# A change to a kernel

A Trainium2 kernel in raw Bass. Each change is traced through the code before it is run; then its result is given, and at the end why.

## The inputs

From the reference program:

~~~python
kernel_name = 'mk_gps_d1_gnn_r32_7830a0'
~~~

The reference program's inputs, by name, type and shape:

~~~text
x: float32 [3125, 256]
src: int32 [53125]
dst: int32 [53125]
edge_type_64: int32 [53125]
L0_gnn_query_emb: float32 [256]
L0_gnn_Wq: float32 [256, 256]
L0_gnn_bq: float32 [256]
L0_gnn_Wk: float32 [256, 256]
L0_gnn_bk: float32 [256]
L0_gnn_Wv: float32 [256, 256]
L0_gnn_bv: float32 [256]
L0_gnn_rel_w: float32 [64, 64]
L0_gnn_Wo: float32 [256, 256]
L0_gnn_bo: float32 [256]
L0_gnn_gamma: float32 [256]
L0_gnn_beta: float32 [256]
L0_mix_Wq: float32 [256, 256]
L0_mix_Wkv: float32 [512, 256]
L0_mix_Wproj: float32 [256, 256]
L0_mix_bproj: float32 [256]
L0_ffn_gate_w: float32 [256, 8]
L0_ffn_gate_b: float32 [8]
L0_ffn_W1: float32 [8, 256, 512]
L0_ffn_b1: float32 [8, 512]
L0_ffn_W2: float32 [8, 512, 256]
L0_ffn_b2: float32 [8, 256]
~~~

## The kernel

This version passes the check below. Parts that the changes do not touch are left out, as marked.

~~~python
from contextlib import ExitStack
# ... lines 2 to 7 stand in the diff
AX = mybir.AxisListType
P = 128
N = 3125
C = 256
NT = (N + P - 1) // P
E_REAL = 53125
ET = (E_REAL + P - 1) // P
H, D = 4, 64
NREL = 64
MD = 32
NS = ET + NT - 1
SC = 4
SP_ = NS // SC
G = 4
NG = NS // G
UN = 10
RG = 5
BIG = 1.0e30
EPS = 1.0e-5
# ... lines 27 to 29 left out
class Seq:
    def __init__(self, eng, sem, base=0, per=None):
        self.eng, self.sem, self.base, self.n, self.per = eng, sem, base, 0, per
    def __call__(self, ins):
        ins.then_inc(self.sem, 1)
        self.n += 1
        self.eng.wait_ge(self.sem, self.base + self.n)
    def close(self):
        assert self.per is None or self.n == self.per, (self.n, self.per)
def wait(eng, sem, count):
# ... lines 40 to 59 stand in the diff
            sp.dma_start(WQM[:, :, :], d["m_WqT"].rearrange("(k p) n -> p k n", p=P)).then_inc(s_ld, 16)
            for j, n in enumerate(("g_bq", "g_bk", "g_bv")):
# ... lines 62 to 77 stand in the diff
            v.memset(T["onesr"][:, :], 1.0).then_inc(s_one, 1)
            v.memset(T["zero"][:, :], 0.0).then_inc(s_one, 1)
            v.wait_ge(s_id, 3)
            q(v.tensor_copy(T["iota_f"][:, :], T["iota_i"][:, :]))
            q(v.tensor_copy(T["iota_p"][:, :], T["iota_pi"][:, :]))
# ... lines 83 to 149 stand in the diff
            pe.wait_ge(s_ld, 160)
# ... lines 151 to 182 stand in the diff
def phase_steps(nc, sem, T, d):
    s_ld, s_v, s_io, s_pe, s_cp, s_g, s_st, s_rdy, s_tr, s_ev = (sem("st_" + n) for n in
        ("loads", "vector", "iota", "products", "copied", "gathered", "stored", "ready", "transposed", "evac"))
    EI, rows, DL = T["EI"], T["rows"], T["DL"]
    with nc.Block() as block:
        @block.sync
        def _(sp):
# ... lines 190 to 197 stand in the diff
            pool.iota(T["t_i"][0:1, :], [[1, ET]], base=0, channel_multiplier=0).then_inc(s_io, 1)
            pool.iota(T["s_i"][:, :], [[SP_, SC]], base=0, channel_multiplier=1).then_inc(s_io, 1)
            pool.wait_ge(s_cp, 1)
            for c in range(SC):
                pool.indirect_dma_start(EI[0:SP_, c, :], None, d["edges"], bass.IndirectOffsetOnAxis(ap=T["tI"][0:SP_, c:c + 1], axis=0)).then_inc(s_g, 16)
        @block.vector
        def _(v):
            q = Seq(v, s_v)
            v.wait_ge(s_ld, 16)
# ... lines 207 to 210 left out
            q(v.tensor_copy(T["st"][0:1, :], T["t_i"][0:1, :]))
            v.tensor_tensor(T["st"][0:1, 1:ET], T["st"][0:1, 1:ET], T["hi"][0:1, 0:ET - 1], ALU.add).then_inc(s_rdy, 1)
            q(v.tensor_copy(T["s_f"][:, :], T["s_i"][:, :]))
            v.wait_ge(s_pe, 1)
            for c in range(SC):
                q(v.tensor_scalar(T["junk"][:, :], T["ps_a"][:, 0:ET], T["s_f"][:, c:c + 1], None, ALU.is_le, ALU.add,
                                  accum_out=T["cnt"][:, c:c + 1]))
            q(v.tensor_scalar(T["cnt"][:, :], T["cnt"][:, :], -1.0, None, ALU.add))
            q(v.tensor_tensor(T["bS"][:, :], T["s_f"][:, :], T["cnt"][:, :], ALU.subtract))
# ... lines 220 to 226 stand in the diff
                q(v.tensor_copy(DL[0:R, c, :], EI[0:R, c, 0:P]))
                q(v.tensor_scalar(DL[0:R, c, :], DL[0:R, c, :], T["b128"][0:R, c:c + 1], -1.0, ALU.subtract, ALU.max))
                q(v.tensor_scalar(DL[0:R, c, :], DL[0:R, c, :], float(P), None, ALU.min))
                q(v.tensor_scalar(T["valid"][0:R, c, :], DL[0:R, c, :], 0.0, None, ALU.is_ge))
                q(v.tensor_scalar(T["junk"][0:R, 0:P], DL[0:R, c, :], float(P), None, ALU.is_lt))
                q(v.tensor_tensor(T["valid"][0:R, c, :], T["valid"][0:R, c, :], T["junk"][0:R, 0:P], ALU.mult))
                for nb, pen in ((1, "penf"), (2, "penb")):
                    q(v.tensor_tensor(T[pen][0:R, c, :], EI[0:R, c, 0:P], EI[0:R, c, nb * P:(nb + 1) * P], ALU.not_equal))
                    q(v.tensor_tensor(T[pen][0:R, c, :], T[pen][0:R, c, :], T["valid"][0:R, c, :], ALU.mult))
# ... lines 236 to 242 stand in the diff
            q(v.tensor_copy(T["DC"][:, :], T["ps_b"][:, 0:NS]))
        @block.tensor
        def _(pe):
            pe.wait_ge(s_rdy, 1)
            pe.matmul(T["ps_a"][:, 0:ET], T["onesr"][0:1, :], T["st"][0:1, :], start=True, stop=True).then_inc(s_pe, 1)
            pe.wait_ge(s_v, 12)
            for c in range(SC):
                m = pe.transpose(T["ps_a"][0:1, c * SP_:(c + 1) * SP_], T["bS"][0:SP_, c:c + 1], T["ident"][0:SP_, 0:SP_])
# ... lines 251 to 264 left out
def feed_indices(a, T, ixs, s_ix, s_used):
    def group(j, u):
        g = UN * j + u
        wait(a, s_used, g - RG + 1)
        a.copy(ixs[:, u % RG, :], T["SRC"][:, bass.ds(g * G, G)]).then_inc(s_ix, 1)
    each_group(a, group)
def gather_rows(pool, table, ixs, rows, s_ix, s_g):
    def group(j, u):
        pool.wait_ge(s_ix, UN * j + u + 1)
        pool.nop(nofuse=True)
        for k in range(G):
            c0 = ((u % RG) * G + k) * C
            pool.indirect_dma_start(rows[:, c0:c0 + C], None, table,
                                    bass.IndirectOffsetOnAxis(ap=ixs[:, u % RG, k:k + 1], axis=0)).then_inc(s_g[u % RG][k], 16)
# ... lines 279 to 281 left out
def phase_scores(nc, sem, T, d):
    s_bc = [sem(f"sc_rows{h}") for h in range(2)]
    s_g = [[sem(f"sc_gathered{h}{k}") for k in range(G)] for h in range(RG)]
    s_ix, s_oh, s_q, s_ku, s_pr, s_done, s_ld, s_rel = (sem("sc_" + n) for n in
        ("indices", "onehots", "products", "modified", "multiplied", "reduced", "loads", "relations"))
    with nc.Block() as block:
        @block.sync
        def _(sp):
            sp.dma_start(T["rel"][:, :], d["g_rel_w"]).then_inc(s_ld, 16)
            def group(j, u):
                g, h = UN * j + u, u % 2
                wait(sp, s_oh, 2 * g - 2)
                sp.dma_start(T["dlb"][:, h, :], d["dl_rows"][bass.ds(g * G, G), :].rearrange("s e -> (s e)").unsqueeze(0).broadcast_to([P, G * P])).then_inc(s_bc[h], 16)
                sp.dma_start(T["tyb"][:, h, :], d["ty_rows"][bass.ds(g * G, G), :].rearrange("s e -> (s e)").unsqueeze(0).broadcast_to([NREL, G * P])).then_inc(s_bc[h], 16)
            each_group(sp, group)
        @block.scalar
        def _(a):
            feed_indices(a, T, T["ixs"], s_ix, s_ku)
        @block.gpsimd
        def _(pool):
# ... lines 302 to 352 stand in the diff
    R, B = SP_, SC * H
    ST, SX, F, penL, LR, E4, CR = (T[n] for n in ("ST", "SX", "F", "penL", "LR", "E4", "CR"))
    S4 = T["S"][:, :].rearrange("p (c s h) -> p c h s", c=SC, h=H)
    def flat(t):
        return t[0:R, :, :].rearrange("p b e -> p (b e)")
    def by_head(pen):
        return pen[0:R, :, :].unsqueeze(2).broadcast_to([R, SC, H, P])
    with nc.Block() as block:
        @block.tensor
        def _(pe):
# ... lines 363 to 366 left out
            for w in range(2):
# ... lines 368 to 371 left out
                m.then_inc(s_e, 1)
# ... lines 373 to 376 left out
            pe.wait_ge(s_x, 1)
# ... lines 378 to 382 left out
        def _(a):
            a.wait_ge(s_in, 1)
            a.activation(ST[0:R, :, :], ST[0:R, :, :], ACT.Exp).then_inc(s_x, 1)
        @block.vector
        def _(v):
# ... lines 388 to 392 left out
            def direction(w, src, out, pen, edge, end, order):
# ... lines 394 to 398 left out
                v.tensor_copy(LR[0:R, 1, :].rearrange("p (c h) -> p c h", h=H),
                              T["rp"][0:R, :].unsqueeze(2).broadcast_to([R, SC, H])).then_inc(s_lr, 1)
                v.wait_ge(s_e, w + 1)
                q(v.tensor_copy(T["E2"][0:H, :, :], T["ps_e"][0:H, :, 0:NS]))
                if w == 0:
                    q(v.tensor_tensor_scan(E4[0:H, :], T["E2"][0:H, 1, :], T["E2"][0:H, 0, :], -BIG, ALU.add, ALU.max))
                    q(v.memset(CR[0:H, 0:1], -BIG))
                    v.tensor_copy(CR[0:H, 1:NS], E4[0:H, 0:NS - 1]).then_inc(s_c, 1)
                else:
                    q(v.tensor_tensor_scan(E4[0:H, ::-1], T["E2"][0:H, 1, ::-1], T["E2"][0:H, 0, ::-1], -BIG, ALU.add, ALU.max))
                    q(v.memset(CR[0:H, NS - 1:NS], -BIG))
                    v.tensor_copy(CR[0:H, 0:NS - 1], E4[0:H, 1:NS]).then_inc(s_c, 1)
# ... lines 411 to 417 left out
            v.tensor_tensor(flat(ST), flat(ST), flat(SX), ALU.subtract).then_inc(s_in, 1)
# ... lines 419 to 421 left out
def phase_aggregate(nc, sem, T, d):
    s_g = [[sem(f"ag_gathered{h}{k}") for k in range(G)] for h in range(RG)]
    s_ix, s_oh, s_w, s_o, s_acc = (sem("ag_" + n) for n in ("indices", "onehots", "weighted", "products", "added"))
    A = C + H
    with nc.Block() as block:
# ... lines 427 to 433 left out
        def _(pe):
            def group(j, u):
                g, h = UN * j + u, u % 2
                pe.wait_ge(s_oh, (g + 1) * G)
                pe.wait_ge(s_w, g + 1)
                wait(pe, s_acc, (g - 1) * G + 1)
                for k in range(G):
# ... lines 441 to 443 left out
                    pe.matmul(o[:, C:A], lhs, T["S"][:, bass.ds((g * G + k) * H, H)], start=True, stop=True).then_inc(s_o, 1)
            each_group(pe, group)
        @block.vector
        def _(v):
            v.memset(T["ACC"][:, :], 0.0).then_inc(s_acc, 1)
            def weigh(j, u):
                g, h = UN * j + u, u % 2
                wait(v, s_o, (g - 1) * G)
                for k in range(G):
                    v.tensor_scalar(T["PM"][:, h, k, :], T["iota_f"][:, :], T["DC"][:, bass.ds(g * G + k, 1)], None, ALU.is_equal).then_inc(s_oh, 1)
                for k in range(G):
                    v.wait_ge(s_g[u % RG][k], landed(j, u))
                v.tensor_tensor(T["WV"][:, h, :].rearrange("p (x d) -> p x d", d=D),
                                T["VG"][:, (u % RG) * G * C:(u % RG + 1) * G * C].rearrange("p (x d) -> p x d", d=D),
# ... lines 458 to 468 stand in the diff
                weigh(0, u)
                add(0, u - 1)
            with v.Fori(1, NG // UN, 1) as j:
                weigh(j, 0)
                add(j - 1, UN - 1)
                for u in range(1, UN):
                    weigh(j, u)
                    add(j, u - 1)
            add(NG // UN - 1, UN - 1)
def phase_combine(nc, sem, T, d):
    s_ld, s_w, s_vt, s_i, s_v, s_c, s_pe, s_ct, s_m, s_a, s_t, s_tc, s_y, s_q, s_sq, s_g, s_xf, s_nd, s_ra, s_gl = (sem("cb_" + n) for n in
        ("loads", "weights", "v_rows", "iota", "vector", "context", "context_turned", "context_copied", "mix_matrix", "scalar",
         "turned", "turned_copied", "rows", "mixed", "variance", "gates", "normed", "denominators", "reciprocals", "logits"))
    A = C + H
    X, rstd, nmr, QT, ACC, Y = (T[n] for n in ("X", "rstd", "nmr", "QT", "ACC", "Y"))
    CH = [(n0, min(512, NT * P - n0)) for n0 in range(0, NT * P, 512)]
    with nc.Block() as block:
        @block.sync
        def _(sp):
            sp.dma_start(T["Wo"][:, :, :], d["g_Wo"].rearrange("(k p) n -> p k n", p=P)).then_inc(s_ld, 16)
            sp.dma_start(T["WP"][:, :, :], d["m_WprojT"].rearrange("(k p) n -> p k n", p=P)).then_inc(s_ld, 16)
            sp.dma_start(T["GW"][:, :, :], d["f_gate_w"].rearrange("(k p) n -> p k n", p=P)).then_inc(s_ld, 16)
            for j, n in enumerate(("g_bo", "m_bproj")):
                sp.dma_start(T["brow2"][0:1, j * C:(j + 1) * C], d[n].rearrange("(a n) -> a n", a=1)).then_inc(s_ld, 16)
            sp.dma_start(T["gbrow"][0:1, :], d["f_gate_b"].rearrange("(a n) -> a n", a=1)).then_inc(s_ld, 16)
            for n in ("gamma", "beta"):
                sp.dma_start(T[n][:, :], d["g_" + n].rearrange("(a n) -> a n", a=1).broadcast_to([P, C])).then_inc(s_ld, 16)
            def rows(i):
                wait(sp, s_vt, i)
                sp.dma_start(T["Vt"][:, :], d["vtab"][bass.ds(i * P, P), :]).then_inc(s_w, 16)
# ... lines 499 to 502 left out
        def _(pool):
            pool.iota(T["bd_o"][:, :], [[0, P]], base=0, channel_multiplier=1).then_inc(s_i, 1)
            pool.iota(T["rank_i"][:, :], [[-1, NEXP]], base=NEXP, channel_multiplier=0).then_inc(s_i, 1)
            pool.iota(T["bd_e"][:, :], [[1, P]], base=0, channel_multiplier=0).then_inc(s_i, 1)
        @block.vector
        def _(v):
# ... lines 509 to 514 left out
            for a in range(2):
                q(v.tensor_scalar(T["KS"][:, a, :], T["BD"][:, :], T["CTX"][:, a, P:P + 1], None, ALU.mult))
                v.tensor_tensor(T["CB"][:, a, :], T["CTX"][:, a, 0:P], T["BD"][:, :], ALU.mult).then_inc(s_c, 1)
# ... lines 518 to 521 left out
            for j, (a, n0, w) in enumerate([(a, n0, w) for a in range(2) for n0, w in CH]):
                v.wait_ge(s_nd, j + 1)
                wait(v, s_ra, j)
                q(v.tensor_scalar(T["dv"][:, 0:w], T["ps_d"][:, j % 2, 0:w], 1e-6, None, ALU.max))
                q(v.reciprocal(T["dv"][:, 0:w], T["dv"][:, 0:w]))
                v.tensor_tensor(QT[:, a, n0:n0 + w], QT[:, a, n0:n0 + w], T["dv"][:, 0:w], ALU.mult).then_inc(s_ra, 1)
            n0 = q.n
# ... lines 529 to 534 left out
            def head(i):
                q = Seq(v, s_v, i * 11 + n0, 11)
                acc = ACC[:, bass.ds(i * A, A)]
# ... lines 538 to 545 left out
                v.tensor_tensor(m3, m3, T["dn"][:, :].unsqueeze(2).broadcast_to([P, H, D]), ALU.mult).then_inc(s_vt, 1)
# ... lines 547 to 552 left out
                v.tensor_tensor(x, x, T["ps_y"][:, C:2 * C], ALU.add).then_inc(s_q, 1)
# ... lines 554 to 558 left out
            def inverse_deviation(k):
                mv = T["mv2"][:, :].rearrange("p (t a) -> p t a", a=2)
                v.tensor_scalar(rstd[:, :], mv[:, :, 1], EPS, None, ALU.add).then_inc(s_sq, 1)
                v.wait_ge(s_a, k)
# ... lines 563 to 582 left out
            def last(i):
                v.wait_ge(s_t, i + NT)
                v.tensor_scalar(T["xn2"][:, :], X[:, bass.ds(i, 1), :].rearrange("p a c -> p (a c)"), rstd[:, bass.ds(i, 1)], nmr[:, bass.ds(i, 1)],
                                ALU.mult, ALU.add).then_inc(s_xf, 1)
# ... lines 587 to 634 left out
        def _(pe):
# ... lines 636 to 648 left out
            def head(i):
                pe.wait_ge(s_vt, i + 1)
                pe.transpose(T["ps_t2"][:, 0, :], T["msg"][:, 0:P], T["ident"][:, :])
                pe.transpose(T["ps_t2"][:, 1, :], T["msg"][:, P:C], T["ident"][:, :]).then_inc(s_t, 1)
                pe.wait_ge(s_tc, 2 * i + 2)
                wait(pe, s_q, i)
# ... lines 655 to 659 left out
                pe.matmul(T["ps_y"][:, C:2 * C], T["onesr"][0:1, :], T["brow2"][0:1, C:2 * C], start=False, stop=True).then_inc(s_y, 1)
# ... lines 661 to 663 left out
            def gates(i):
                pe.wait_ge(s_xf, i + 1)
                pe.transpose(T["ps_t2"][:, 0, :], T["xn2"][:, 0:P], T["ident"][:, :])
                pe.transpose(T["ps_t2"][:, 1, :], T["xn2"][:, P:C], T["ident"][:, :]).then_inc(s_t, 1)
                pe.wait_ge(s_tc, 2 * NT + 2 * i + 2)
                wait(pe, s_g, i)
                for k in range(2):
                    pe.matmul(T["ps_y"][:, 0:NEXP], T["mT"][:, k, :], T["GW"][:, k, :], start=(k == 0), stop=False)
                pe.matmul(T["ps_y"][:, 0:NEXP], T["onesr"][0:1, :], T["gbrow"][0:1, :], start=False, stop=True).then_inc(s_gl, 1)
# ... lines 673 to 676 left out
def phase_experts(nc, sem, T, d):
    s_w = [sem(f"ex_weights{h}") for h in range(2)]
    s_b, s_h, s_hg, s_y, s_acc, s_ct, s_cc, s_o = (sem("ex_" + n) for n in
# ... lines 680 to 683 left out
    X, XF = T["X"], T["XF"]
    with nc.Block() as block:
        @block.sync
        def _(sp):
# ... lines 688 to 695 left out
            for t in range(NT):
                r = min(P, N - t * P)
                sp.dma_start(d["out"][t * P:t * P + r, :], X[0:r, t, :]).then_inc(s_o, 16)
            sp.wait_ge(s_o, 16 * NT)
        @block.tensor
        def _(pe):
            pe.wait_ge(s_b, 16)
            for t in range(NT):
                if t:
                    pe.wait_ge(s_cc, t)
                pe.transpose(T["ps_w"][0:NEXP, 0:P], T["CW"][:, t, :], T["ident"][:, :]).then_inc(s_ct, 1)
# ... lines 707 to 736 left out
        def _(a):
            for t in range(NT):
                a.wait_ge(s_ct, t + 1)
                a.copy(T["cT"][0:NEXP, :], T["ps_w"][0:NEXP, 0:P]).then_inc(s_cc, 1)
            for e in range(NEXP):
                a.wait_ge(s_w[e % 2], 48 * (e // 2 + 1))
                def chunk(j):
                    g = e * NCH + j
                    a.wait_ge(s_y, g * TC + NT)
                    for m in range(HC):
                        a.wait_ge(s_h, g * HC + m + 1)
                        a.activation(T["HT"][:, m, :].rearrange("p (w n) -> p w n", w=2), T["ps_h"][:, m % 2, :, 0:CW_ // 2], ACT.Gelu,
                                     bias=T["b1"][:, e % 2, m:m + 1]).then_inc(s_hg, 1)
# ... lines 750 to 753 left out
        def _(v):
            for t in range(NT):
                v.wait_ge(s_y, t + 1)
                v.tensor_tensor(X[:, t, :], X[:, t, :], T["ps_o2"][:, 0, 0:C], ALU.add).then_inc(s_acc, 1)
            for e in range(NEXP):
                with v.Fori(0, NCH, 1) as j:
                    for t in range(TC):
                        n = (e * NCH + j) * TC + t
                        v.wait_ge(s_y, n + 1 + NT)
                        v.wait_ge(s_acc, n + NT)
                        x = X[:, bass.ds(j * TC + t, 1), :].rearrange("p a c -> p (a c)")
                        v.scalar_tensor_tensor(out=x, in0=T["ps_o2"][:, t % 2, 0:C], scalar=T["CW"][:, bass.ds(j * TC + t, 1), e:e + 1].rearrange("p a b -> p (a b)"),
                                               in1=x, op0=ALU.mult, op1=ALU.add).then_inc(s_acc, 1)
DRAM_IN = ["x", "edges", "g_query", "g_Wq", "g_bq", "g_Wk", "g_bk", "g_Wv", "g_bv", "g_rel_w", "g_Wo", "g_bo", "g_gamma",
           "g_beta", "m_WqT", "m_WkvT", "m_WprojT", "m_bproj", "f_gate_w", "f_gate_b", "f_W1", "f_b1", "f_W2", "f_b2"]
# ... lines 769 to 776 stand in the diff
        T = {}
        def sbuf(stack, spec):
            for n, (shape, dt) in spec.items():
                T[n] = stack.enter_context(nc.sbuf_tensor(n, list(shape), dt))
        def psum(stack, spec):
            for n, (shape, dt) in spec.items():
                T[n] = stack.enter_context(nc.psum_tensor(n, list(shape), dt))
        sbuf(ctx, {"X": ((P, NT, C), F32), "rstd": ((P, NT), F32), "nmr": ((P, NT), F32), "QT": ((P, 2, NT * P), F32),
                   "CTX": ((P, 2, P + 1), F32), "iota_f": ((P, P), F32), "iota_p": ((P, 1), F32), "ident": ((P, P), F32),
# ... lines 786 to 813 stand in the diff
            with ExitStack() as ph:
                sbuf(ph, {"ST": ((P, SC * H, P), F32), "SX": ((P, SC * H, P), F32), "F": ((P, SC * H, P), F32),
                          "penL": ((P, SC * H, P), F32), "LR": ((P, 2, SC * H), F32), "rp": ((P, SC), F32),
                          "E2": ((H, 2, NS), F32), "E4": ((H, NS), F32), "CR": ((H, NS), F32), "inj": ((P, SC * H), F32)})
                psum(ph, {"ps_s": ((P, SC, 512), F32), "ps_e": ((P, 2, 512), F32), "ps_c2": ((P, SC * H), F32)})
                phase_softmax_weights(nc, sem, T, d)
            with ExitStack() as ph:
                sbuf(ph, {"VG": ((P, RG * G * C), F32), "WV": ((P, 2, G * C), F32), "PM": ((P, 2, G, P), F32), "ixv": ((P, RG, G), I32)})
                psum(ph, {"ps_o": ((P, 2 * G, 512), F32)})
                phase_aggregate(nc, sem, T, d)
            if dbg == "S":
                s_o = sem("s_o")
                with nc.Block() as block:
                    @block.sync
                    def _(sp):
                        sp.dma_start(d["out_S"], T["S"][:, :]).then_inc(s_o, 16)
                        sp.dma_start(d["out_A"], T["ACC"][:, :]).then_inc(s_o, 16)
# ... lines 831 to 833 left out
        with ExitStack() as ph:
# ... lines 835 to 843 left out
            phase_combine(nc, sem, T, d)
        with ExitStack() as ph:
# ... lines 846 to 848 left out
            phase_experts(nc, sem, T, d)
# ... lines 850 to 883 left out
~~~

## The check

Each version is built for the chip and then run in the instruction-level simulator with its race detector on. The run must end, and the outputs must be finite and agree with the reference within bounds. A version can fail by a data race, a semaphore race, a deadlock, NaN or inf, wrong values, a read of memory that it has not written, or a refusal by the build. The simulator fills memory that was never written with NaN and refuses most reads of bytes that still belong to an earlier tile.

## Change 1, to the kernel above

~~~diff
--- before.py
+++ after.py
@@ -2,6 +2,7 @@
 import concourse.bass as bass
 from concourse import mybir
 F32 = mybir.dt.float32
+BF16 = mybir.dt.bfloat16
 I32 = mybir.dt.int32
 ALU = mybir.AluOpType
 ACT = mybir.ActivationFunctionType
@@ -40,20 +41,30 @@
     if isinstance(count, int) and count <= 0:
         return
     eng.wait_ge(sem, count)
+def each_tile(eng, body):
+    body(0, 0)
+    with eng.Fori(0, (NT - 1) // 2, 1) as j:
+        body(2 * j + 1, 1)
+        body(2 * j + 2, 0)
+def load_values(nc, engine, ap, high):
+    return nc.values_load_multi_w_load_instructions(ap, engines=(engine,), min_val=0, max_val=high,
+                                                    skip_runtime_bounds_check_because="the step list holds node blocks only")[1]
 def phase_project(nc, sem, T, d):
-    s_ld, s_x, s_v, s_a, s_t, s_tc, s_mm = (sem(n) for n in
-        ("pj_loads", "pj_x", "pj_vector", "pj_scalar", "pj_transposed", "pj_xnT", "pj_products"))
-    s_id, s_one, s_kv, s_ctx, s_e, s_sq, s_xn, s_kvb, s_k, s_mn, s_ev = (sem(n) for n in
-        ("pj_iota", "pj_const", "pj_kv_stored", "pj_context", "pj_exp", "pj_sqrt", "pj_xn", "pj_kv_ready", "pj_k", "pj_min", "pj_evac"))
+    s_ld, s_x, s_id, s_one, s_v, s_sq, s_a, s_p = (sem("pj_" + n) for n in
+        ("loads", "x", "iota", "constants", "vector", "variance", "deviation", "pool"))
+    s_xn, s_t, s_tc, s_mm, s_r, s_e, s_vb, s_k, s_qf, s_q3, s_kvb, s_ctx = (sem("pj_" + n) for n in
+        ("normed", "turned", "turned_copied", "products", "negative_part", "exp", "v_copied", "evacuated", "q_ready", "q_split",
+         "kv_ready", "context"))
+    s_kv = [sem(f"pj_kv_stored{h}") for h in range(2)]
     X, W, WQM, rstd, nmr = T["X"], T["W"], T["WQM"], T["rstd"], T["nmr"]
-    stats, xnb, xnT, kvb, mn, ex, kb, vb = (T[n] for n in ("stats", "xnb", "xnT", "kvb", "mn", "ex", "kb", "vb"))
-    ps_t, ps_n, ps_q, ps_c = T["ps_t"], T["ps_n"], T["ps_q"], T["ps_c"]
-    NLOAD = 8 + 4 + 1
+    xnb, xnT, kvb, ex, kb, vb, qf = (T[n] for n in ("xnb", "xnT", "kvb", "ex", "kb", "vb", "qf"))
+    ps_t, ps_n, ps_c = T["ps_t"], T["ps_n"], T["ps_c"]
+    XQ = 5
     with nc.Block() as block:
         @block.sync
         def _(sp):
-            for t in range(0, NT, 5):
-                sp.dma_start(X[:, t:t + 5, :], d["x"][t * P:(t + 5) * P, :].rearrange("(t p) c -> p t c", p=P)).then_inc(s_x, 16)
+            for t in range(0, NT, NT // XQ):
+                sp.dma_start(X[:, t:t + NT // XQ, :], d["x"][t * P:(t + NT // XQ) * P, :].rearrange("(t p) c -> p t c", p=P)).then_inc(s_x, 16)
             for j, n in enumerate(("g_Wq", "g_Wk", "g_Wv")):
                 sp.dma_start(W[:, :, j * C:(j + 1) * C], d[n].rearrange("(k p) n -> p k n", p=P)).then_inc(s_ld, 16)
             sp.dma_start(W[:, :, 3 * C:5 * C], d["m_WkvT"].rearrange("(k p) n -> p k n", p=P)).then_inc(s_ld, 16)
@@ -62,16 +73,35 @@
                 sp.dma_start(T["brow"][0:1, j * C:(j + 1) * C], d[n].rearrange("(a n) -> a n", a=1)).then_inc(s_ld, 16)
             for k in range(2):
                 sp.dma_start(T["qe"][:, k:k + 1], d["g_query"][k * P:(k + 1) * P].rearrange("(p a) -> p a", a=1)).then_inc(s_ld, 16)
-            with sp.Fori(0, NT, 1) as i:
+            def store(i, h):
                 sp.wait_ge(s_kvb, 2 * i + 2)
-                sp.dma_start(d["ktab"][bass.ds(i * P, P), :], kvb[:, 0:C]).then_inc(s_kv, 16)
-                sp.dma_start(d["vtab"][bass.ds(i * P, P), :], kvb[:, C:2 * C]).then_inc(s_kv, 16)
-            sp.wait_ge(s_kv, 32 * NT)
+                sp.dma_start(d["ktab"][bass.ds(i * P, P), :], kvb[:, h, 0:C]).then_inc(s_kv[h], 16)
+                sp.dma_start(d["vtab"][bass.ds(i * P, P), :], kvb[:, h, C:2 * C]).then_inc(s_kv[h], 16)
+            each_tile(sp, store)
+            for h in range(2):
+                sp.wait_ge(s_kv[h], 32 * ((NT + 1 - h) // 2))
         @block.gpsimd
         def _(pool):
             pool.iota(T["iota_i"][:, :], [[1, P]], base=0, channel_multiplier=0).then_inc(s_id, 1)
             pool.iota(T["iota_pi"][:, :], [[1, 1]], base=0, channel_multiplier=1).then_inc(s_id, 1)
             pool.iota(T["node_i"][:, :], [[P, NT]], base=0, channel_multiplier=1).then_inc(s_id, 1)
+            def split(i, h):
+                q = Seq(pool, s_p, 4 * i, 4)
+                def part(n):
+                    return T["Q3"][:, bass.ds(i * 3 * C + n * C, C)]
+                pool.wait_ge(s_qf, i + 1)
+                pool.nop(nofuse=True)
+                q(pool.tensor_copy(part(0), qf[:, h, :]))
+                pool.nop(nofuse=True)
+                q(pool.tensor_tensor(qf[:, h, :], qf[:, h, :], part(0), ALU.subtract))
+                pool.nop(nofuse=True)
+                q(pool.tensor_copy(part(1), qf[:, h, :]))
+                pool.nop(nofuse=True)
+                q(pool.tensor_tensor(qf[:, h, :], qf[:, h, :], part(1), ALU.subtract))
+                q.close()
+                pool.nop(nofuse=True)
+                pool.tensor_copy(part(2), qf[:, h, :]).then_inc(s_q3, 1)
+            each_tile(pool, split)
         @block.vector
         def _(v):
             q = Seq(v, s_v)
@@ -83,67 +113,95 @@
             q(v.tensor_copy(T["mask"][:, :], T["node_i"][:, :]))
             q(v.tensor_scalar(T["mask"][:, :], T["mask"][:, :], float(N), None, ALU.is_lt))
             v.tensor_scalar(T["ident"][:, :], T["iota_f"][:, :], T["iota_p"][:, 0:1], None, ALU.is_equal).then_inc(s_one, 1)
+            v.wait_ge(s_ld, 16 * 10)
+            q(v.tensor_scalar(T["qe"][:, :], T["qe"][:, :], 0.1, None, ALU.mult))
+            v.wait_ge(s_one, 3)
+            for k in range(2):
+                v.tensor_scalar(T["qbc"][:, k, :], T["onesr"][:, :], T["qe"][:, k:k + 1], None, ALU.mult).then_inc(s_sq, 1)
             for t in range(NT):
-                if t % 5 == 0:
-                    v.wait_ge(s_x, 80)
-                q(v.bn_stats(stats[:, 0:6], X[:, t, :]))
-                q(v.bn_aggr(T["mv"][:, t, :], stats[:, 0:6]))
-            q(v.tensor_scalar(rstd[:, :], T["mv"][:, :, 1], EPS, None, ALU.add))
-            v.engine_nop().then_inc(s_sq, 1)
+                if t == 0:
+                    v.wait_ge(s_x, 16 * XQ)
+                v.bn_stats(T["stats"][:, t, :], X[:, t, :]).then_inc(s_v, 1)
+                q.n += 1
+            for t in range(NT):
+                v.wait_ge(s_v, q.n - NT + t + 1)
+                v.bn_aggr(T["mv"][:, t, :], T["stats"][:, t, :]).then_inc(s_v, 1)
+            q.n += NT
+            v.wait_ge(s_v, q.n)
+            v.tensor_scalar(rstd[:, :], T["mv"][:, :, 1], EPS, None, ALU.add).then_inc(s_sq, 1)
+            v.wait_ge(s_mm, 1)
+            q(v.tensor_copy(T["bias"][:, 0:512], ps_n[:, 0, 0, :]))
+            q(v.tensor_copy(T["bias"][:, 512:768], ps_n[:, 0, 1, 0:256]))
+            q(v.tensor_scalar(T["bias"][:, 0:C], T["bias"][:, 0:C], 0.125, None, ALU.mult))
             v.wait_ge(s_a, 1)
             q(v.reciprocal(rstd[:, :], rstd[:, :]))
             q(v.tensor_tensor(nmr[:, :], T["mv"][:, :, 0], rstd[:, :], ALU.mult))
             q(v.tensor_scalar(nmr[:, :], nmr[:, :], -1.0, None, ALU.mult))
-            v.wait_ge(s_ld, 16 * 10)
-            q(v.tensor_scalar(T["qe"][:, :], T["qe"][:, :], 0.1, None, ALU.mult))
-            v.wait_ge(s_one, 3)
-            for k in range(2):
-                q(v.tensor_scalar(T["qbc"][:, k, :], T["onesr"][:, :], T["qe"][:, k:k + 1], None, ALU.mult))
-            v.engine_nop().then_inc(s_sq, 1)
-            v.wait_ge(s_mm, 1)
-            q(v.tensor_copy(T["bias"][:, 0:512], ps_n[:, 0, :]))
-            q(v.tensor_copy(T["bias"][:, 512:768], ps_n[:, 1, 0:256]))
-            q(v.tensor_scalar(T["bias"][:, 0:C], T["bias"][:, 0:C], 0.125, None, ALU.mult))
-            n0 = q.n
-            v.memset(T["vb"][:, :, :], 0.0).then_inc(s_v, 1)
-            n0 += 1
-            def tile(i):
-                q = Seq(v, s_v, i * 3 + n0, 3)
-                wait(v, s_t, i)
-                v.tensor_scalar(xnb[:, :], X[:, bass.ds(i, 1), :].rearrange("p a c -> p (a c)"), rstd[:, bass.ds(i, 1)],
+            for h in range(2):
+                q(v.tensor_copy(vb[:, h, :, P:P + 1], T["onesr"][:, 0:2].unsqueeze(2)))
+            def normalise(i, h):
+                wait(v, s_t, i - 1)
+                v.tensor_scalar(xnb[:, h, :], X[:, bass.ds(i, 1), :].rearrange("p a c -> p (a c)"), rstd[:, bass.ds(i, 1)],
                                 nmr[:, bass.ds(i, 1)], ALU.mult, ALU.add).then_inc(s_xn, 1)
+            def evacuate(i, h):
                 v.wait_ge(s_mm, i + 2)
-                v.scalar_tensor_tensor(out=T["QN"][:, bass.ds(i * C, C)], in0=ps_n[:, 0, 0:C], scalar=0.125,
-                                       in1=T["bias"][:, 0:C], op0=ALU.mult, op1=ALU.add).then_inc(s_ev, 1)
-                wait(v, s_kv, i * 32)
-                v.tensor_tensor(kvb[:, 0:C], ps_n[:, 0, C:2 * C], T["bias"][:, C:2 * C], ALU.add).then_inc(s_kvb, 1)
-                v.tensor_tensor(kvb[:, C:2 * C], ps_n[:, 1, 0:C], T["bias"][:, 2 * C:3 * C], ALU.add).then_inc(s_kvb, 1)
-                wait(v, s_e, i)
-                v.tensor_scalar(mn[:, 0:C], ps_n[:, 1, C:2 * C], 0.0, None, ALU.min).then_inc(s_mn, 1)
-                v.tensor_scalar(mn[:, C:2 * C], ps_q[:, 0:C], 0.0, None, ALU.min).then_inc(s_mn, 1)
-                wait(v, s_ctx, i)
-                q(v.tensor_copy(vb[:, :, 0:P], ps_n[:, 2, 0:C].rearrange("p (a c) -> p a c", a=2)))
+                wait(v, s_q3, i - 1)
+                v.scalar_tensor_tensor(out=qf[:, h, :], in0=ps_n[:, h, 0, 0:C], scalar=0.125,
+                                       in1=T["bias"][:, 0:C], op0=ALU.mult, op1=ALU.add).then_inc(s_qf, 1)
+                if not isinstance(i, int) or i >= 2:
+                    v.wait_ge(s_kv[h], (i - h) * 16)
+                v.tensor_tensor(kvb[:, h, 0:C], ps_n[:, h, 0, C:2 * C], T["bias"][:, C:2 * C], ALU.add).then_inc(s_kvb, 1)
                 v.wait_ge(s_e, i + 1)
-                q(v.scalar_tensor_tensor(out=kb[:, :], in0=ps_n[:, 1, C:2 * C], scalar=0.0, in1=ex[:, 0:C], op0=ALU.max, op1=ALU.add))
-                q(v.scalar_tensor_tensor(out=T["QT"][:, :, bass.ds(i * P, P)], in0=ps_q[:, 0:C].rearrange("p (a c) -> p a c", a=2),
-                                         scalar=0.0, in1=ex[:, C:2 * C].rearrange("p (a c) -> p a c", a=2), op0=ALU.max, op1=ALU.add))
-                q.close()
-                v.tensor_copy(vb[:, :, P:P + 1], T["mask"][:, bass.ds(i, 1)].unsqueeze(1).broadcast_to([P, 2, 1])).then_inc(s_k, 1)
-            tile(0)
-            with v.Fori(1, NT, 1) as i:
-                tile(i)
+                v.tensor_tensor(kvb[:, h, C:2 * C], ps_n[:, h, 1, 0:C], T["bias"][:, 2 * C:3 * C], ALU.add).then_inc(s_kvb, 1)
+                v.scalar_tensor_tensor(out=T["QT"][:, :, bass.ds(i * P, P)], in0=ps_n[:, h, 2, C:2 * C].rearrange("p (a c) -> p a c", a=2),
+                                       scalar=0.0, in1=ex[:, h, C:2 * C].rearrange("p (a c) -> p a c", a=2), op0=ALU.max, op1=ALU.add).then_inc(s_v, 1)
+                wait(v, s_ctx, i - 1)
+                v.scalar_tensor_tensor(out=kb[:, h, :], in0=ps_n[:, h, 1, C:2 * C], scalar=0.0, in1=ex[:, h, 0:C], op0=ALU.max,
+                                       op1=ALU.add).then_inc(s_v, 1)
+                v.wait_ge(s_v, q.n + 2 * i + 2)
+                v.tensor_scalar(kb[:, h, :], kb[:, h, :], T["mask"][:, bass.ds(i, 1)], None, ALU.mult).then_inc(s_k, 1)
+            normalise(0, 0)
+            normalise(1, 1)
+            evacuate(0, 0)
+            with v.Fori(0, (NT - 3) // 2, 1) as j:
+                normalise(2 * j + 2, 0)
+                evacuate(2 * j + 1, 1)
+                normalise(2 * j + 3, 1)
+                evacuate(2 * j + 2, 0)
+            normalise(NT - 1, 0)
+            evacuate(NT - 2, 1)
+            evacuate(NT - 1, 0)
             v.wait_ge(s_ctx, NT + 1)
-            q = Seq(v, s_v, n0 + 3 * NT)
-            q(v.tensor_copy(T["CTX"][:, :, :], ps_c[:, :, :]))
+            v.tensor_copy(T["CTX"][:, :, :], ps_c[:, :, :]).then_inc(s_v, 1)
         @block.scalar
         def _(a):
-            a.wait_ge(s_sq, 1)
+            a.wait_ge(s_sq, 3)
             a.activation(rstd[:, :], rstd[:, :], ACT.Sqrt).then_inc(s_a, 1)
-            with a.Fori(0, NT, 1) as i:
+            def copy_turned(i, h):
                 a.wait_ge(s_t, i + 1)
-                a.copy(xnT[:, :, :], ps_t[:, :, :]).then_inc(s_tc, 1)
-                a.wait_ge(s_mn, 2 * i + 2)
-                a.activation(ex[:, :], mn[:, :], ACT.Exp).then_inc(s_e, 1)
+                wait(a, s_mm, i)
+                a.copy(xnT[:, h, :, :], ps_t[:, :, :]).then_inc(s_tc, 1)
+            def parts(i, h):
+                a.wait_ge(s_mm, i + 2)
+                wait(a, s_k, i - 1)
+                a.activation(ex[:, h, 0:C], ps_n[:, h, 1, C:2 * C], ACT.Relu, scale=-1.0).then_inc(s_r, 1)
+                a.activation(ex[:, h, C:2 * C], ps_n[:, h, 2, C:2 * C], ACT.Relu, scale=-1.0).then_inc(s_r, 1)
+                wait(a, s_ctx, i - 1)
+                a.copy(vb[:, h, :, 0:P], ps_n[:, h, 2, 0:C].rearrange("p (a c) -> p a c", a=2)).then_inc(s_vb, 1)
+                a.wait_ge(s_r, 2 * i + 2)
+                a.wait_ge(s_vb, i + 1)
+                a.activation(ex[:, h, :], ex[:, h, :], ACT.Exp, scale=-1.0).then_inc(s_e, 1)
+            copy_turned(0, 0)
+            copy_turned(1, 1)
+            parts(0, 0)
+            with a.Fori(0, (NT - 3) // 2, 1) as j:
+                copy_turned(2 * j + 2, 0)
+                parts(2 * j + 1, 1)
+                copy_turned(2 * j + 3, 1)
+                parts(2 * j + 2, 0)
+            copy_turned(NT - 1, 0)
+            parts(NT - 2, 1)
+            parts(NT - 1, 0)
         @block.tensor
         def _(pe):
             pe.wait_ge(s_one, 3)
@@ -151,32 +209,51 @@
             pe.wait_ge(s_sq, 2)
             for b, (c0, c1) in enumerate(((0, 512), (512, 768))):
                 for k in range(2):
-                    pe.matmul(ps_n[:, b, 0:c1 - c0], T["qbc"][:, k, :], W[:, k, c0:c1], start=(k == 0), stop=False)
-                m = pe.matmul(ps_n[:, b, 0:c1 - c0], T["onesr"][0:1, :], T["brow"][0:1, c0:c1], start=False, stop=True)
+                    pe.matmul(ps_n[:, 0, b, 0:c1 - c0], T["qbc"][:, k, :], W[:, k, c0:c1], start=(k == 0), stop=False)
+                m = pe.matmul(ps_n[:, 0, b, 0:c1 - c0], T["onesr"][0:1, :], T["brow"][0:1, c0:c1], start=False, stop=True)
             m.then_inc(s_mm, 1)
             for a in range(2):
                 pe.matmul(ps_c[:, a, :], T["zero"][:, 0:P], T["zero"][:, 0:P + 1], start=True, stop=False, skip_group_check=True)
-            def tile(i):
+            def turn(i, h):
                 pe.wait_ge(s_xn, i + 1)
-                pe.transpose(ps_t[:, 0, :], xnb[:, 0:P], T["ident"][:, :])
-                pe.transpose(ps_t[:, 1, :], xnb[:, P:C], T["ident"][:, :]).then_inc(s_t, 1)
+                wait(pe, s_tc, i)
+                pe.transpose(ps_t[:, 0, :], xnb[:, h, 0:P], T["ident"][:, :])
+                pe.transpose(ps_t[:, 1, :], xnb[:, h, P:C], T["ident"][:, :]).then_inc(s_t, 1)
+            def project(i, h):
                 pe.wait_ge(s_tc, i + 1)
-                wait(pe, s_k, i)
+                wait(pe, s_k, i - 1)
+                wait(pe, s_vb, i - 1)
                 for b, (c0, c1) in enumerate(((0, 512), (512, 1024), (1024, 1280))):
                     for k in range(2):
-                        pe.matmul(ps_n[:, b, 0:c1 - c0], xnT[:, k, :], W[:, k, c0:c1], start=(k == 0), stop=(k == 1))
+                        pe.matmul(ps_n[:, h, b, 0:c1 - c0], xnT[:, h, k, :], W[:, k, c0:c1], start=(k == 0), stop=(k == 1))
                 for o in range(2):
                     for k in range(2):
-                        m = pe.matmul(ps_q[:, o * P:(o + 1) * P], WQM[:, k, o * P:(o + 1) * P], xnT[:, k, :],
-                                      start=(k == 0), stop=(k == 1))
+                        m = pe.matmul(ps_n[:, h, 2, C + o * P:C + (o + 1) * P], WQM[:, k, o * P:(o + 1) * P], xnT[:, h, k, :],
+                                      start=(k == 0), stop=(k == 1), skip_group_check=True)
                 m.then_inc(s_mm, 1)
+            def context(i, h):
                 pe.wait_ge(s_k, i + 1)
+                pe.wait_ge(s_vb, i + 1)
                 for a in range(2):
-                    m = pe.matmul(ps_c[:, a, :], kb[:, a * P:(a + 1) * P], vb[:, a, :], start=False, stop=False, skip_group_check=True)
+                    m = pe.matmul(ps_c[:, a, :], kb[:, h, a * P:(a + 1) * P], vb[:, h, a, :], start=False, stop=False, skip_group_check=True)
                 m.then_inc(s_ctx, 1)
-            tile(0)
-            with pe.Fori(1, NT, 1) as i:
-                tile(i)
+            pe.wait_ge(s_v, 5 + 2 * NT + 3)
+            turn(0, 0)
+            turn(1, 1)
+            project(0, 0)
+            with pe.Fori(0, (NT - 3) // 2, 1) as j:
+                turn(2 * j + 2, 0)
+                project(2 * j + 1, 1)
+                context(2 * j, 0)
+                turn(2 * j + 3, 1)
+                project(2 * j + 2, 0)
+                context(2 * j + 1, 1)
+            turn(NT - 1, 0)
+            project(NT - 2, 1)
+            context(NT - 3, 0)
+            project(NT - 1, 0)
+            context(NT - 2, 1)
+            context(NT - 1, 0)
             for a in range(2):
                 m = pe.matmul(ps_c[:, a, :], T["zero"][:, 0:P], T["zero"][:, 0:P + 1], start=False, stop=True, skip_group_check=True)
             m.then_inc(s_ctx, 1)
@@ -190,8 +267,8 @@
             sp.dma_start(T["last_i"][0:1, :], d["edges"][:, P - 1:P].rearrange("t a -> a t"), allow_slow_non_contiguous=True).then_inc(s_ld, 16)
             sp.wait_ge(s_rdy, 2)
             for c in range(SC):
-                sp.dma_start(d["dl_rows"][c * SP_:(c + 1) * SP_, :], DL[0:SP_, c, :]).then_inc(s_st, 16)
-                sp.dma_start(d["ty_rows"][c * SP_:(c + 1) * SP_, :], rows[0:SP_, c, :]).then_inc(s_st, 16)
+                sp.dma_start(d["dl_rows"][c * SP_:(c + 1) * SP_, :], rows[0:SP_, 0, c, :]).then_inc(s_st, 16)
+                sp.dma_start(d["ty_rows"][c * SP_:(c + 1) * SP_, :], rows[0:SP_, 1, c, :]).then_inc(s_st, 16)
             sp.wait_ge(s_st, 2 * SC * 16)
         @block.gpsimd
         def _(pool):
@@ -220,7 +297,8 @@
             v.tensor_copy(T["tI"][:, :], T["cnt"][:, :]).then_inc(s_cp, 1)
             q(v.tensor_scalar(T["b128"][:, :], T["bS"][:, :], float(P), None, ALU.mult))
             v.wait_ge(s_pe, 2)
-            q(v.tensor_copy(T["bRow"][0:1, :], T["ps_a"][0:1, 0:NS]))
+            q(v.tensor_scalar(T["qRow"][0:1, :], T["ps_a"][0:1, 0:NS], float(3 * C), None, ALU.mult))
+            q(v.tensor_scalar(T["aRow"][0:1, :], T["ps_a"][0:1, 0:NS], float(C + H), None, ALU.mult))
             v.wait_ge(s_g, 16 * SC)
             R = SP_
             for c in range(SC):
@@ -236,7 +314,8 @@
                     q(v.tensor_scalar(T[pen][0:R, c, :], T[pen][0:R, c, :], -BIG, None, ALU.mult))
                 q(v.tensor_scalar(T["valid"][0:R, c, :], T["valid"][0:R, c, :], -1.0, BIG, ALU.add, ALU.mult))
                 q(v.tensor_copy(T["srow"][0:R, c, :], EI[0:R, c, 3 * P:4 * P]))
-                q(v.tensor_copy(rows[0:R, c, :], EI[0:R, c, 4 * P:5 * P]))
+                q(v.tensor_copy(rows[0:R, 1, c, :], EI[0:R, c, 4 * P:5 * P]))
+                q(v.tensor_copy(rows[0:R, 0, c, :], DL[0:R, c, :]))
             v.engine_nop().then_inc(s_rdy, 1)
             v.wait_ge(s_pe, 3)
             q(v.tensor_copy(T["SRC"][:, :], T["ps_a"][:, 0:NS]))
@@ -302,51 +381,78 @@
             gather_rows(pool, d["ktab"], T["ixs"], T["KG"], s_ix, s_g)
         @block.tensor
         def _(pe):
-            pe.wait_ge(s_rel, 1)
+            pe.wait_ge(s_rel, 6)
             def group(j, u):
                 g, h = UN * j + u, u % 2
                 pe.wait_ge(s_oh, 2 * g + 2)
                 wait(pe, s_pr, g - 1)
+                at = load_values(nc, mybir.EngineType.PE, T["qRow"][0:1, bass.ds(g * G, G)], (NT - 1) * 3 * C)
                 for k in range(G):
-                    b = pe.value_load(T["bRow"][0:1, bass.ds(g * G + k, 1)], min_val=0, max_val=NT - 1)
-                    pe.matmul(T["ps_qe"][:, h, k, :], T["PT"][:, h, k * P:(k + 1) * P], T["QN"][:, bass.ds(b * C, C)], start=True, stop=True)
-                    m = pe.matmul(T["ps_u"][:, h, k, :], T["OT"][:, h, k * P:(k + 1) * P], T["rel"][:, :], start=True, stop=True)
+                    for n in range(3):
+                        pe.matmul(T["ps_qe"][:, h, k, :], T["PT"][:, h, k * P:(k + 1) * P], T["Q3"][:, bass.ds(at[k] + n * C, C)],
+                                  start=(n == 0), stop=(n == 2))
+                    for n in range(3):
+                        m = pe.matmul(T["ps_u"][:, h, k, :], T["OT"][:, h, k * P:(k + 1) * P], T["rel3"][:, n, :],
+                                      start=(n == 0), stop=(n == 2))
                 m.then_inc(s_q, 1)
             each_group(pe, group)
         @block.vector
         def _(v):
             v.wait_ge(s_ld, 16)
-            v.tensor_scalar(T["rel"][:, :], T["rel"][:, :], 0.2, None, ALU.mult).then_inc(s_rel, 1)
+            q = Seq(v, s_rel)
+            q(v.tensor_scalar(T["rel"][:, :], T["rel"][:, :], 0.2, None, ALU.mult))
+            q(v.tensor_copy(T["rel3"][:, 0, :], T["rel"][:, :]))
+            q(v.tensor_tensor(T["rel"][:, :], T["rel"][:, :], T["rel3"][:, 0, :], ALU.subtract))
+            q(v.tensor_copy(T["rel3"][:, 1, :], T["rel"][:, :]))
+            q(v.tensor_tensor(T["rel"][:, :], T["rel"][:, :], T["rel3"][:, 1, :], ALU.subtract))
+            q(v.tensor_copy(T["rel3"][:, 2, :], T["rel"][:, :]))
             def onehots(j, u):
                 g, h = UN * j + u, u % 2
                 v.wait_ge(s_bc[h], 32 * (j * (UN // 2) + u // 2 + 1))
                 wait(v, s_q, g - 1)
                 v.tensor_scalar(T["PT"][:, h, :], T["dlb"][:, h, :], T["iota_p"][:, 0:1], None, ALU.is_equal).then_inc(s_oh, 1)
                 v.tensor_scalar(T["OT"][:, h, :], T["tyb"][:, h, :], T["iota_p"][0:NREL, 0:1], None, ALU.is_equal).then_inc(s_oh, 1)
-            def finish(j, u):
+            def modify(j, u):
                 g, h = UN * j + u, u % 2
                 for k in range(G):
                     v.wait_ge(s_g[u % RG][k], landed(j, u))
                 v.wait_ge(s_q, g + 1)
-                wait(v, s_done, g)
+                wait(v, s_done, g - 1)
                 KG = T["KG"][:, (u % RG) * G * C:(u % RG + 1) * G * C]
-                v.tensor_tensor(T["KU"][:, :].rearrange("p (s h d) -> p s h d", s=G, h=H), KG.rearrange("p (s h d) -> p s h d", s=G, h=H),
+                v.tensor_tensor(T["KU"][:, h, :].rearrange("p (s h d) -> p s h d", s=G, h=H), KG.rearrange("p (s h d) -> p s h d", s=G, h=H),
                                 T["ps_u"][:, h, :, :].unsqueeze(2).broadcast_to([P, G, H, D]), ALU.add).then_inc(s_ku, 1)
+            def multiply(j, u):
+                g, h = UN * j + u, u % 2
                 v.wait_ge(s_ku, g + 1)
-                v.tensor_tensor(T["KU"][:, :], T["KU"][:, :], T["ps_qe"][:, h, :, :].rearrange("p s c -> p (s c)"), ALU.mult).then_inc(s_pr, 1)
+                v.tensor_tensor(T["KU"][:, h, :], T["KU"][:, h, :], T["ps_qe"][:, h, :, :].rearrange("p s c -> p (s c)"), ALU.mult).then_inc(s_pr, 1)
+            def reduce(j, u):
+                g, h = UN * j + u, u % 2
                 v.wait_ge(s_pr, g + 1)
-                v.tensor_reduce(T["S"][:, bass.ds(g * G * H, G * H)], T["KU"][:, :].rearrange("p (x d) -> p x d", d=D), AX.X, ALU.add).then_inc(s_done, 1)
+                v.tensor_reduce(T["S"][:, bass.ds(g * G * H, G * H)], T["KU"][:, h, :].rearrange("p (x d) -> p x d", d=D), AX.X, ALU.add).then_inc(s_done, 1)
+            def ahead(j, u):
+                return (j, u - 1) if u else (j - 1, UN - 1)
             onehots(0, 0)
-            for u in range(1, UN):
+            onehots(0, 1)
+            modify(0, 0)
+            for u in range(2, UN):
+                multiply(0, u - 2)
                 onehots(0, u)
-                finish(0, u - 1)
+                modify(0, u - 1)
+                reduce(0, u - 2)
             with v.Fori(1, NG // UN, 1) as j:
-                onehots(j, 0)
-                finish(j - 1, UN - 1)
-                for u in range(1, UN):
+                for u in range(UN):
+                    one = ahead(j, u)
+                    two = ahead(*one)
+                    multiply(*two)
                     onehots(j, u)
-                    finish(j, u - 1)
-            finish(NG // UN - 1, UN - 1)
+                    modify(*one)
+                    reduce(*two)
+            last = NG // UN - 1
+            multiply(last, UN - 2)
+            modify(last, UN - 1)
+            reduce(last, UN - 2)
+            multiply(last, UN - 1)
+            reduce(last, UN - 1)
 def phase_softmax_weights(nc, sem, T, d):
     s_v, s_pe, s_in, s_lr, s_e, s_c, s_x, s_ev = (sem("sm_" + n) for n in
         ("vector", "rows", "ready", "ends", "ends_turned", "carry", "exp", "evac"))
@@ -458,11 +564,11 @@
                                 T["S"][:, bass.ds(g * G * H, G * H)].unsqueeze(2).broadcast_to([P, G * H, D]), ALU.mult).then_inc(s_w, 1)
             def add(j, u):
                 g, h = UN * j + u, u % 2
+                at = load_values(nc, mybir.EngineType.DVE, T["aRow"][0:1, bass.ds(g * G, G)], (NT - 1) * A)
                 for k in range(G):
-                    b = v.value_load(T["bRow"][0:1, bass.ds(g * G + k, 1)], min_val=0, max_val=NT - 1)
                     v.wait_ge(s_o, g * G + k + 1)
                     v.wait_ge(s_acc, g * G + k + 1)
-                    acc = T["ACC"][:, bass.ds(b * A, A)]
+                    acc = T["ACC"][:, bass.ds(at[k], A)]
                     v.tensor_tensor(acc, acc, T["ps_o"][:, h * G + k, 0:A], ALU.add).then_inc(s_acc, 1)
             weigh(0, 0)
             for u in range(1, UN):
@@ -769,8 +875,8 @@
 def build(nc, d, dbg=None):
     d["ktab"] = nc.dram_tensor("ktab", (NT * P, C), F32).ap()
     d["vtab"] = nc.dram_tensor("vtab", (NT * P, C), F32).ap()
-    d["dl_rows"] = nc.dram_tensor("dl_rows", (NS, P), F32).ap()
-    d["ty_rows"] = nc.dram_tensor("ty_rows", (NS, P), F32).ap()
+    d["dl_rows"] = nc.dram_tensor("dl_rows", (NS, P), BF16).ap()
+    d["ty_rows"] = nc.dram_tensor("ty_rows", (NS, P), BF16).ap()
     with ExitStack() as ctx:
         def sem(name):
             return ctx.enter_context(nc.semaphore(name))
@@ -786,28 +892,28 @@
                    "onesr": ((P, P), F32), "zero": ((P, P + 1), F32)})
         sbuf(ctx, {"CW": ((P, NT, NEXP), F32), "ACC": ((P, NT * (C + H)), F32)})
         with ExitStack() as gnn:
-            sbuf(gnn, {"QN": ((P, NT * C), F32)})
+            sbuf(gnn, {"Q3": ((P, NT * 3 * C), BF16)})
             with ExitStack() as ph:
                 sbuf(ph, {"W": ((P, 2, 5 * C), F32), "WQM": ((P, 2, C), F32), "brow": ((1, 3 * C), F32), "qe": ((P, 2), F32),
-                          "qbc": ((P, 2, P), F32), "bias": ((P, 3 * C), F32), "stats": ((P, 6), F32), "mv": ((P, NT, 2), F32),
-                          "xnb": ((P, C), F32), "xnT": ((P, 2, P), F32), "kvb": ((P, 2 * C), F32), "mn": ((P, 2 * C), F32),
-                          "ex": ((P, 2 * C), F32), "kb": ((P, C), F32), "vb": ((P, 2, P + 1), F32), "mask": ((P, NT), F32),
+                          "qbc": ((P, 2, P), F32), "bias": ((P, 3 * C), F32), "stats": ((P, NT, 6), F32), "qf": ((P, 2, C), F32), "mv": ((P, NT, 2), F32),
+                          "xnb": ((P, 2, C), F32), "xnT": ((P, 2, 2, P), F32), "kvb": ((P, 2, 2 * C), F32),
+                          "ex": ((P, 2, 2 * C), F32), "kb": ((P, 2, C), F32), "vb": ((P, 2, 2, P + 1), F32), "mask": ((P, NT), F32),
                           "iota_i": ((P, P), I32), "iota_pi": ((P, 1), I32), "node_i": ((P, NT), I32)})
-                psum(ph, {"ps_n": ((P, 3, 512), F32), "ps_q": ((P, 512), F32), "ps_t": ((P, 2, P), F32), "ps_c": ((P, 2, P + 1), F32)})
+                psum(ph, {"ps_n": ((P, 2, 3, 512), F32), "ps_t": ((P, 2, P), F32), "ps_c": ((P, 2, P + 1), F32)})
                 phase_project(nc, sem, T, d)
-            sbuf(gnn, {"SRC": ((P, NS), I32), "DC": ((P, NS), F32), "bRow": ((1, NS), I32), "penf": ((P, SC, P), F32),
+            sbuf(gnn, {"SRC": ((P, NS), I32), "DC": ((P, NS), F32), "qRow": ((1, NS), I32), "aRow": ((1, NS), I32), "penf": ((P, SC, P), F32),
                        "penb": ((P, SC, P), F32), "valid": ((P, SC, P), F32), "S": ((P, NS * H), F32)})
             with ExitStack() as ph:
                 sbuf(ph, {"last_i": ((1, ET), I32), "t_i": ((1, ET), I32), "hi": ((1, ET), F32), "st": ((1, ET), F32),
                           "s_i": ((P, SC), I32), "s_f": ((P, SC), F32), "junk": ((P, ET), F32), "cnt": ((P, SC), F32),
                           "bS": ((P, SC), F32), "b128": ((P, SC), F32), "tI": ((P, SC), I32), "EI": ((P, SC, 5 * P), I32),
-                          "DL": ((P, SC, P), F32), "rows": ((P, SC, P), F32), "srow": ((P, SC, P), F32)})
+                          "DL": ((P, SC, P), F32), "rows": ((P, 2, SC, P), BF16), "srow": ((P, SC, P), F32)})
                 psum(ph, {"ps_a": ((P, 512), F32), "ps_b": ((P, 512), F32)})
                 phase_steps(nc, sem, T, d)
             with ExitStack() as ph:
-                sbuf(ph, {"dlb": ((P, 2, G * P), F32), "tyb": ((NREL, 2, G * P), F32), "ixs": ((P, RG, G), I32),
-                          "KG": ((P, RG * G * C), F32), "PT": ((P, 2, G * P), F32), "OT": ((NREL, 2, G * P), F32),
-                          "rel": ((NREL, D), F32), "KU": ((P, G * C), F32)})
+                sbuf(ph, {"dlb": ((P, 2, G * P), BF16), "tyb": ((NREL, 2, G * P), BF16), "ixs": ((P, RG, G), I32),
+                          "KG": ((P, RG * G * C), F32), "PT": ((P, 2, G * P), BF16), "OT": ((NREL, 2, G * P), BF16), "rel3": ((NREL, 3, D), BF16),
+                          "rel": ((NREL, D), F32), "KU": ((P, 2, G * C), F32)})
                 psum(ph, {"ps_qe": ((P, 2, G, C), F32), "ps_u": ((P, 2, G, 2 * D), F32)})
                 T["ps_u"] = T["ps_u"][:, :, :, 0:D]
                 phase_scores(nc, sem, T, d)
~~~

### Trace

1. The hunks, in order.
- Names: BF16, `each_tile` and `load_values` are added.
- `phase_project`: renamed semaphores, with `s_kv` split into two. `kvb`, `xnb`, `xnT`, `ex`, `kb`, `vb`, `qf` have two halves. `ps_n` becomes (P,2,3,512) and takes in `ps_q`. Pool writes `Q3`. All engines are software-pipelined.
- `phase_steps`: `bRow` becomes `qRow` and `aRow`; `rows` is bf16 with two planes.
- `phase_scores`: bf16 one-hots, three matmuls per product, `rel3`, `KU` doubled, vector order skewed.
- `phase_aggregate`: offsets come from `aRow`.
- Allocations: `dl_rows` and `ty_rows` are bf16, and tiles are resized.

2. Constants. NT=25, ET=416, NS=440, SP_=110, NG=110. `each_tile` runs (0,0), then j=0..11 gives (1,1),(2,0)…(23,1),(24,0). Each tile occurs once, with h its parity.

3. Setup counts on `s_v`. The printed Seq calls give iota_f, iota_p, mask, mask = 4, then qe = 5. Stats raise it to 30 and aggregates to 55. `v.wait_ge(s_v, q.n - NT + t + 1)` is 6+t, the t-th stats; all increments are from one FIFO engine. The bias trio makes 58, and PE waits `5 + 2 * NT + 3` = 58 before any project overwrites `ps_n[:, 0]`. The count agrees. Reciprocal and nmr add 3 and the ones columns 2, so `q.n` = 63.

4. `s_sq`: two qbc increments, then rstd. PE waits 2 and scalar waits 3. Could rstd supply PE's second count? Rstd is issued after both qbc instructions on the same FIFO engine and behind `v.wait_ge(s_v, q.n)`, so the second increment is qbc's. The bias matmuls need 10 loads (3+1+1+3+2), which is 160.

5. Does the pipeline start? normalise 0 and 1 → turn 0 → copy_turned 0 (`s_t`≥1) → turn 1 (`s_tc`≥1) → project 0, `s_mm`=2. parts 0 gives `s_e`=1; evacuate 0 gives `s_k`=1. Trip j=0: normalise 2 needs `s_t`≥1; turn 2 needs `s_xn`≥3 and `s_tc`≥2; copy_turned 2 needs `s_mm`≥2; project 1 gives 3; context 0 needs `s_k`≥1 and `s_vb`≥1. No wait refers to something later on its own engine.
Middle trip j=5: project 12 needs `s_k`≥11, that is evacuate 10, already issued before evacuate 11.
The last trip, j=10, ends with normalise 23, evacuate 22, context 21. The tail does turn 24, project 23, context 22, project 24, context 23, context 24. evacuate 24 wants `s_ctx`≥23, supplied by context 22, ahead of project 24. It drains, and `NT + 1` is met by the closing zero matmuls.

6. Reuse of halves. `xnb[h]`: `s_t`≥i-1 means transpose i-2 is done. `xnT[h]`: `s_mm`≥i means project i-2, given the bias increment. `ps_t`: `s_tc`≥i. `ex[h]`: `s_k`≥i-1, and the mask multiply follows `v.wait_ge(s_v, q.n + 2 * i + 2)`, hence the QT and kb reads. `kb[h]` and `vb[h]`: `s_ctx`≥i-1. `ps_n[h]`: PE waits both `s_k` and `s_vb` at i-1; earlier reads on each engine complete in FIFO order.

7. PSUM banks, where vector and scalar now read the same projection. The Trainium skill's PSUM page says two engines on one bank and quadrant collide, even read against read. Vector touches `ps_n[:, h, 0]` first, which scalar never reads. The reads of banks 1 and 2 come after `v.wait_ge(s_e, i + 1)`, and Exp follows waits on `s_r` and `s_vb`, so scalar has finished there. PE meanwhile works on the other half's three banks.
Could `ps_t` (1024 B) share a bank with `ps_c` (1032 B)? Packed behind whole banks, `ps_c[:, 1, :]` would occupy bytes 1540 to 2056 and straddle a bank, which one matmul cannot target. The passing version had the same pair behind four whole banks, so they must be in separate banks; the sum is 6+1+1 = 8.

8. Bank `ps_n[:, h, 2]` holds V columns and then the query products. Each `start` clears the bank's bits, but the earlier group has already ended and its data stays. No two accumulations are interleaved.

9. `s_kv[h]`: evacuate i waits (i-h)*16; i=4 waits 64 = two even stores of 32. The next store of that half is issued only after this write, so no later DMA can fill the count. Final waits: 32·13 and 32·12.

10. Pool split. `s_p` rises 4 per tile, matching `4 * i`; each step waits for its predecessor. Operands are SBUF only, f32 and bf16. `qf[h]` is rewritten after `s_q3`≥i-1, meaning tile i-2 fully split. The parts cover columns i·768 to i·768+767, so every byte of `Q3` is written in this block, before scores.

11. Values. exp(-relu(-x)) equals exp(min(x,0)). The mask moves to kb, while the ones column stays 1; the key sum is the same, and padded rows add zero. Three bf16 parts carry about 24 bits of the query and of `rel`; a one-hot operand makes each product exact.

12. Steps phase. `qRow` is at most 24·768 = 18432 and `aRow` at most 6240, exact as integers. DL lies in -1..128 and relation ids in 0..63, exact in bf16; the DMA has equal dtypes at both ends. PE's later waits are in left-out lines; the printed `s_rdy` increment still follows all these copies, and `pe.wait_ge(s_v, 12)` precedes the added ones.

13. Scores order: onehots 0, 1, modify 0, then multiply 0, onehots 2, modify 1, reduce 0. onehots 2 needs `s_q`≥1 (group 0 done); PE group 2 needs `s_pr`≥1 (multiply 0). modify g needs `s_done`≥g-1, that is reduce g-2, issued one round before. At j=1,u=0: multiply 8, onehots 10, modify 9, reduce 8. The tail issues multiply 108, modify 109, reduce 108, multiply 109, reduce 109. All 110 groups occur once. `ps_qe[h]` fills two banks and `ps_u[h]` one, so PE and vector are on different banks. Gather slots still free on `s_ku`, which modify raises.
The rel chain has six Seq steps and PE waits 6. The largest `Q3` slice ends at 18432+512+256 = 19200 = NT·3·C.

14. `load_values` passes one row of four int32 to a builder helper whose return layout is not printed; taking `[1]` as the value list is consistent with `at[k]`. Both row tiles were written in the steps block.

15. Space: scores holds about 81 KB persistent, 38 KB of `Q3`, 20 KB shared and 38 KB own, some 178 KB against about 208 KiB, with some tiles unseen. The semaphores grow by only a few.

16. Weighing. No fault was found on the printed lines. The riskiest new access is vector and scalar sharing `ps_n[:, h]`, closed by `v.wait_ge(s_e, i + 1)` before banks 1 and 2 are read. Residual doubt is the helper and left-out lines. The forecast is a pass.

Verdict before the run: it passes the check (chance of passing: 84 in 100).

### Result

The version passed the check.

## Why change 1 passed

A near version failed with a data race:

~~~text
PsumBankConflict: PSUM bank conflict (core 0): Activation READ(ps_n) and the earlier DVE READ(ps_n) both use PSUM bank 1, partitions 0-31, and nothing orders them: the earlier instruction is DVE instruction #74 and engine Activation is only synchronized with DVE instructions through #71.
Prior Instruction I-357 : DVE TensorTensor out=[dt.float32@kvb_set+256:[[1024, 128], [1, 256]]] in=[dt.float32@ps_n_set+512:[[3072, 128], [1, 256]], dt.float32@bias_set+512:[[768, 128], [1, 256]]] op=AluOpType.add  update:S[pj_kv_ready]++1
[cut]
~~~

From that version to this one:

~~~diff
--- before.py
+++ after.py
@@ -152,6 +152,6 @@
                     v.wait_ge(s_kv[h], (i - h) * 16)
                 v.tensor_tensor(kvb[:, h, 0:C], ps_n[:, h, 0, C:2 * C], T["bias"][:, C:2 * C], ALU.add).then_inc(s_kvb, 1)
+                v.wait_ge(s_e, i + 1)
                 v.tensor_tensor(kvb[:, h, C:2 * C], ps_n[:, h, 1, 0:C], T["bias"][:, 2 * C:3 * C], ALU.add).then_inc(s_kvb, 1)
-                v.wait_ge(s_e, i + 1)
                 v.scalar_tensor_tensor(out=T["QT"][:, :, bass.ds(i * P, P)], in0=ps_n[:, h, 2, C:2 * C].rearrange("p (a c) -> p a c", a=2),
                                        scalar=0.0, in1=ex[:, h, C:2 * C].rearrange("p (a c) -> p a c", a=2), op0=ALU.max, op1=ALU.add).then_inc(s_v, 1)
@@ -190,4 +190,5 @@
                 a.copy(vb[:, h, :, 0:P], ps_n[:, h, 2, 0:C].rearrange("p (a c) -> p a c", a=2)).then_inc(s_vb, 1)
                 a.wait_ge(s_r, 2 * i + 2)
+                a.wait_ge(s_vb, i + 1)
                 a.activation(ex[:, h, :], ex[:, h, :], ACT.Exp, scale=-1.0).then_inc(s_e, 1)
             copy_turned(0, 0)
~~~

The easiest break was in `ps_n`, which vector and scalar now both read for the same tile. Bank 1 of a half holds V-table columns 0:C, read by vector into `kvb[:, h, C:2 * C]`, and k columns C:2C, read by scalar's Relu. Bank 2 holds scalar's `vb` copy and Relu source, and vector's QT source. The PSUM page gives the rule: two engines on one bank and quadrant at once collide, reads against reads included.

Vector starts with bank 0, which scalar does not read, and then stands at `v.wait_ge(s_e, i + 1)`. Exp raises `s_e` only after `a.wait_ge(s_r, 2 * i + 2)` and `a.wait_ge(s_vb, i + 1)`, so all three scalar reads have completed before vector reads bank 1 or 2.

In the near version the wait stood one instruction later. The message names that add, writing `kvb_set+256` from `ps_n_set+512`, against an Activation read of bank 1, with nothing ordering them. Moving the wait above it orders that pair. The added `s_vb` wait is on the copy out of bank 2; that half of the edit has no message of its own.

On a chip. No chip run of this version is shown, and a pass in the simulator leaves that open.

The trace in hindsight. The forecast was right, and step 7 decided it: it names the shared banks and the wait on `s_e` that separates the engines. Step 3's reason, "all increments are from one FIFO engine", stands: the PSUM page calls VectorE's queue strict FIFO. Step 1's "All engines are software-pipelined" is too wide, since sync and Pool run `each_tile` one tile after another with no skew; nothing later rests on it. Step 10's counts, step 5's trips and step 13's tail recount correctly. Step 7's separate banks for `ps_t` and `ps_c` and step 14's helper layout rested on inference; the pass settles both for the simulator. Step 15's total was partial, and the build accepted it. Step 12's later PE waits lie in left-out lines.

To carry over. When a change lets scalar and vector both read one PSUM tile, list the bank of every read on each side and find the semaphore wait that separates each shared bank, reads against reads included.
